# A change to a kernel

A Trainium2 kernel in Tile. Each change is traced through the code before it is run; then its result is given, and at the end why.

## The reference

~~~python
import numpy as np
import jax
import jax.numpy as jnp
def _softmax(x, axis=-1):
    return jax.nn.softmax(x, axis=axis)
def _gelu(x):
    return jax.nn.gelu(x, approximate=True)
def _silu(x):
    return jax.nn.silu(x)
def _sigmoid(x):
    return jax.nn.sigmoid(x)
def _layernorm(x, axis=-1, eps=1e-5):
    m = jnp.mean(x, axis=axis, keepdims=True)
    v = jnp.var(x, axis=axis, keepdims=True)
    return (x - m) / jnp.sqrt(v + eps)
def _scatter_add(tgt, idx, src, axis=0):
    return tgt.at[idx].add(src)
def _segment_sum(src, seg, n):
    return jax.ops.segment_sum(src, seg, n)
kernel_name = 'mk_adj_preln_d2_adj_512_aa432c'
def setup_inputs(seed: int = 0):
    np.random.seed(seed)
    _w = jnp.asarray
    def _rec_inputs():
        import jax
        import jax.numpy as jnp
        _gk = jax.random.key(seed)
        x = -0.0003929 + 0.9999 * jax.random.normal(jax.random.fold_in(_gk, 1), (32, 512, 512), jnp.float32)
        _w = (1.0 + jnp.arange(512, dtype=jnp.float32)) ** -0.5
        _w = _w / _w.mean()
        _pij = jnp.clip(0.03125 * _w[:, None] * _w[None, :], 0.0, 1.0)
        _a = jax.random.uniform(jax.random.fold_in(_gk, 2), (32, 512, 512)) < _pij
        _a = jnp.logical_or(_a, jnp.eye(512, dtype=bool))
        _af = _a.astype(jnp.float32)
        _af = _af * jax.random.uniform(jax.random.fold_in(_gk, 3), (32, 512, 512), jnp.float32, 0.05, 1)
        adj = _af
        _nm = jnp.ones((32, 512), dtype=bool)
        nodemask = jnp.where(_nm, 1.0, 0.0).astype(jnp.float32)
        return x, adj, nodemask
    x, adj, nodemask = _rec_inputs()
    def _L0_gnn_setup():
        import jax, jax.numpy as jnp
        import numpy as np
        EPS = 1e-06
        key = jax.random.key(seed)
        k1, k2, k3 = jax.random.split(key, 3)
        B, N, F, O = (8, 4096, 512, 512)
        x = jax.random.normal(k1, (B, N, F), dtype=jnp.float32)
        adj = jax.random.uniform(k2, (B, N, N), dtype=jnp.float32)
        W = jax.random.normal(k3, (O, 2 * F), dtype=jnp.float32) * (1.0 / np.sqrt(2 * F))
        return {'x': x, 'adj': adj, 'W': W}
    _L0_gnn_all = _L0_gnn_setup()
    _L0_gnn_in = {k: v for k, v in _L0_gnn_all.items() if k in ('W', )}
    del _L0_gnn_all
    def _L1_gnn_setup():
        import jax, jax.numpy as jnp
        import numpy as np
        B, N, IN_DIM, ATT_DIM = (2, 8192, 512, 512)
        key = jax.random.key(seed)
        k1, k2, k3, k4 = jax.random.split(key, 4)
        X = jax.random.normal(k1, (B, N, IN_DIM), dtype=jnp.float32)
        adj = jax.random.uniform(k2, (B, N, N), dtype=jnp.float32)
        mask = jnp.ones((B, N), dtype=jnp.float32)
        Wqk = jax.random.normal(k3, (IN_DIM, 2 * ATT_DIM), dtype=jnp.float32) / np.sqrt(IN_DIM)
        Wv = jax.random.normal(k4, (IN_DIM, IN_DIM), dtype=jnp.float32) / np.sqrt(IN_DIM)
        return {'X': X, 'adj': adj, 'mask': mask, 'Wqk': Wqk, 'Wv': Wv}
    _L1_gnn_all = _L1_gnn_setup()
    _L1_gnn_in = {k: v for k, v in _L1_gnn_all.items() if k in ('Wqk', 'Wv', )}
    del _L1_gnn_all
    return {
        "x": x,
        "adj": adj,
        "nodemask": nodemask,
        "L0_gnn_W": _L0_gnn_in["W"],
        "L1_gnn_Wqk": _L1_gnn_in["Wqk"],
        "L1_gnn_Wv": _L1_gnn_in["Wv"],
    }
def reference(x, adj, nodemask, L0_gnn_W, L1_gnn_Wqk, L1_gnn_Wv):
    import jax
    import jax.numpy as jnp
    def _L0_gnn_ref(x, adj, W):
        import jax, jax.numpy as jnp
        import numpy as np
        EPS = 1e-06
        deg = jnp.sum(adj, axis=-1, keepdims=True)
        agg = jnp.einsum('bij,bjf->bif', adj, x) / jnp.maximum(deg, EPS)
        cat = jnp.concatenate([x, agg], axis=2)
        out = jnp.einsum('bnf,of->bno', cat, W)
        return jax.nn.relu(out)
    def _L1_gnn_ref(X, adj, mask, Wqk, Wv):
        import jax, jax.numpy as jnp
        import numpy as np
        B, N, IN_DIM, ATT_DIM = (2, 8192, 512, 512)
        qk = X @ Wqk
        q, k = jnp.split(qk, 2, axis=-1)
        v = X @ Wv
        att_dim = q.shape[-1]
        inv_scale = 1.0 / jnp.sqrt(jnp.float32(att_dim))
        k_m = k * mask[:, :, None]
        agg = jnp.einsum('bij,bjd->bid', adj, k_m)
        w = inv_scale * mask * jnp.einsum('bid,bid->bi', q, agg)
        L = jax.nn.softmax(w, axis=1)[:, :, None] * v
        return L
    h = jnp.maximum(_layernorm(x, axis=-1), 0.0)
    x = x + _L0_gnn_ref(h, adj, L0_gnn_W)
    h = jnp.maximum(_layernorm(x, axis=-1), 0.0)
    x = x + _L1_gnn_ref(h, adj, nodemask, L1_gnn_Wqk, L1_gnn_Wv)
    return x
~~~

## The kernel

This version passes the check below. Parts that the changes do not touch are left out, as marked.

~~~python
import math
from contextlib import ExitStack
import concourse.bass as bass
import concourse.tile as tile
from concourse import mybir
from concourse.bass import ts
from concourse.masks import make_identity
from concourse._compat import with_exitstack
from concourse.bass_isa import ReduceOp
F32 = mybir.dt.float32
AF = mybir.ActivationFunctionType
ALU = mybir.AluOpType
AX = mybir.AxisListType
P = 128
DEG_EPS = 1e-6
LN_EPS = 1e-5
@with_exitstack
def kernel_body(
    ctx: ExitStack,
    tc: tile.TileContext,
    x: bass.AP,
    adj: bass.AP,
# ... lines 23 to 27 left out
):
    nc = tc.nc
    B, N, F = x.shape
    C = N // P
    H = F // 2
    Q = 4
    R = 32
    assert N == F == 512 and w0.shape[0] == F and wv.shape[1] == F and B > 3
    scale = 1.0 / math.sqrt(wqk.shape[1] // 2)
    const = ctx.enter_context(tc.tile_pool(name="const", bufs=1))
    big = ctx.enter_context(tc.tile_pool(name="big", bufs=1))
    small = ctx.enter_context(tc.tile_pool(name="small", bufs=2))
    dram = ctx.enter_context(tc.tile_pool(name="dram", bufs=2, space=bass.MemoryType.DRAM))
    ps_m = ctx.enter_context(tc.tile_pool(name="ps_m", bufs=6, space=bass.MemoryType.PSUM))
    ps_r = ctx.enter_context(tc.tile_pool(name="ps_r", bufs=2, space=bass.MemoryType.PSUM))
    LEFT = {1: 0, 2: 1, 3: 2, 4: 3, 5: 4, 6: 5, 7: 6}
    RIGHT = {1: 0, 2: 2, 3: 3, 4: 1, 5: 4, 6: 5, 7: 6}
    LEFT_IN = {1: 0, 2: 2, 3: 1, 4: 3, 5: 4, 6: 5, 7: 6}
    PLACE = {2: 0, 3: 1, 4: 2, 7: 3, 1: 4, 6: 5, 5: 6}
    AT = {p: j for j, p in PLACE.items()}
    ORDER = [1, 2, 6, 5, 7, 3, 4]
    def slots(tag, bufs, name, pool=None):
        return (pool or big).tile([P, 7, 2, H], F32, tag=tag, bufs=bufs, name=name)
    def block(name):
        return big.tile([P, 2, H], F32, tag="tmp", bufs=4, name=name)
    def mm_tile(name):
        return ps_m.tile([P, 2, H], F32, tag="m", name=name)
    def seed_tile(name):
        return ps_r.tile([P, 2, H], F32, tag="r", name=name)
    def add(o, a, b, on=None):
        (on or nc.vector).tensor_tensor(o, a, b, op=ALU.add)
    def sub(o, a, b, on=None):
        (on or nc.vector).tensor_tensor(o, a, b, op=ALU.subtract)
    def copy(o, i):
        nc.scalar.activation(o, i, AF.Copy)
    def left_sums(s, on=None):
        return [
            lambda: add(s(4), s(2), s(3), on), lambda: sub(s(6), s(0), s(2), on),
            lambda: sub(s(5), s(4), s(0), on), lambda: sub(s(2), s(1), s(5), on),
        ]
    def right_sums(s, on=None):
        return [
            lambda: sub(s(4), s(1), s(0), on), lambda: sub(s(6), s(3), s(1), on),
            lambda: sub(s(5), s(3), s(4), on), lambda: sub(s(1), s(2), s(5), on),
        ]
    def of(t):
        return lambda i: t[:, i]
    def block_product(k, p, lt, rt, first):
        right = rt(k)
        for rc in range(2):
            for dk in range(2):
                nc.tensor.matmul(
                    p[:, rc, :],
                    lt[:, LEFT[k], dk, ts(rc, P)],
                    right[:, dk, :],
                    start=first and rc == 0 and dk == 0,
                    stop=True,
                    skip_group_check=True,
                )
    def product(name, terms, place, finish, seed=False):
        def m(k, p, first):
            for n, (lt, rt) in enumerate(terms):
                block_product(k, p, lt, rt, first and n == 0)
                yield
        pp = mm_tile(f"pp_{name}")
        yield from m(1, pp, True)
        if seed:
            pr = seed_tile(f"pr_{name}")
            copy(pr, pp)
            pq = mm_tile(f"pq_{name}")
            yield from m(5, pq, True)
            m5 = block(f"m5_{name}")
            copy(m5, pq)
            yield from m(6, pp, False)
            c12 = place(0, 1)
            copy(c12, pp)
            yield from m(2, pr, False)
            finish(0, 0, None, pr, None)
        else:
            c11 = place(0, 0)
            copy(c11, pp)
            pr = mm_tile(f"pr_{name}")
            yield from m(2, pr, True)
            finish(0, 0, c11, pr, c11)
            yield from m(6, pp, False)
            c12 = place(0, 1)
            copy(c12, pp)
            pq = mm_tile(f"pq_{name}")
            yield from m(5, pq, True)
            m5 = block(f"m5_{name}")
            copy(m5, pq)
        yield from m(7, pp, False)
        c22 = place(1, 1)
        copy(c22, pp)
        finish(1, 1, c22, m5, c22)
        yield from m(3, pq, False)
        finish(0, 1, c12, pq, c12)
        yield from m(4, pp, False)
        finish(1, 0, None, pp, None)
    def right(t):
        return lambda k: t[:, RIGHT[k]]
    def run(phase, n, plan):
        for i in range(n):
            if phase is not None:
                next(phase)
            for f in plan.get(i, []):
                f()
        if phase is not None:
            assert next(phase, "end") == "end"
    class Later:
        def __init__(self, tiles, c):
            self.tiles, self.c = tiles, c
        def __getitem__(self, k):
            return self.tiles[self.c][k]
    class Plan(dict):
        def at(self, n, f, *args):
            self.setdefault(n, []).append(lambda: f(*args))
    def by_rows(src):
        t = src.rearrange("(q c r) f -> q r c f", q=Q, c=C)
        return [t[q] for q in range(Q)]
    def load_rows(t, src):
        for q, rows in enumerate(by_rows(src)):
            nc.sync.dma_start(out=t[q * R:(q + 1) * R, :, :], in_=rows)
    def half_tile(name):
        return big.tile([P, 2, 512], F32, tag="n", bufs=2, name=name)
    def half_rows(t, src, h):
        for q, rows in enumerate(by_rows(src)):
            nc.sync.dma_start(out=t[q * R:(q + 1) * R, :, :], in_=rows[:, 2 * h:2 * h + 2, :])
    def exchange(src, name, t=None):
        if t is None:
            t = big.tile([P, 8, P], F32, tag="s", bufs=2, name=name)
        for q in range(Q):
            nc.sync.dma_start(out=t[q * R:(q + 1) * R, :, :], in_=src[:, :, ts(q, P)].rearrange("k r j -> r k j"))
        return t
    mhalf = const.tile([P, C], F32, name="mhalf")
    nc.vector.memset(mhalf, -0.5)
    X, AT_, DEG, W, Y, H1M, H1T, U, TV = ({} for _ in range(9))
    def xu_tile(name):
        return big.tile([P, C * 512], F32, tag="xu", bufs=2, name=name)
    def room_x(b):
        t = xu_tile(f"xu_{b}")
        X[b] = t.rearrange("p (c f) -> p c f", c=C)
        U[b] = t.rearrange("p (k i f) -> p k i f", k=4, i=2)
    def load_x(b):
        room_x(b)
        load_rows(X[b], x[b])
    def norm_tiles(name):
        k = name[0]
        mv = small.tile([P, C, 2], F32, tag=f"mv{k}", name=f"mv{name}")
        rstd = small.tile([P, C], F32, tag=f"rstd{k}", name=f"rstd{name}")
        nmr = small.tile([P, C], F32, tag=f"nmr{k}", name=f"nmr{name}")
        return mv, rstd, nmr
    def statistics(src, t, c, name):
        st = small.tile([P, 6], F32, tag="st", bufs=4, name=f"st{name}_{c}")
        nc.vector.bn_stats(st, src)
        nc.vector.bn_aggr(t[0][:, c, :], st)
    def variance(t, a=0, b=C):
        mv, rstd, nmr = t
        nc.vector.tensor_scalar(rstd[:, a:b], mv[:, a:b, 1], LN_EPS, None, op0=ALU.add)
        nc.gpsimd.tensor_tensor(rstd[:, a:b], rstd[:, a:b], mhalf[:, a:b], op=ALU.pow)
    def shift(t, a=0, b=C):
        mv, rstd, nmr = t
        nc.vector.scalar_tensor_tensor(
            nmr[:, a:b], mv[:, a:b, 0], -1.0, rstd[:, a:b], op0=ALU.mult, op1=ALU.mult
        )
    def normalize(o, i, t, c):
        nc.scalar.activation(o, i, AF.Relu, scale=t[1][:, c:c + 1], bias=t[2][:, c:c + 1])
    def scratch(tag, name):
        return dram.tile([C, P, 512], F32, tag=tag, name=name)
    def halves(d):
        return d.rearrange("(h c) (q r) j -> h (c q) r j", h=2, q=Q)
    class Turned:
        def __init__(self, tag, b):
            self.d = scratch(f"d{tag}", f"d{tag}_{b}")
            self.tag, self.b = tag, b
            self.s = {}
        def read(self, h):
            self.s[h] = exchange(halves(self.d)[h], f"s{self.tag}_{self.b}_{h}")
        def turn(self, h, dst):
            o = dst[:, 2 * h:2 * h + 2, :, :].rearrange("p a b (k r) -> p k (a b) r", r=R)
            nc.vector.transpose(o, self.s.pop(h).rearrange("p k (c r) -> p k c r", r=R))
        def turn_slot(self, h, a, slot):
            o = slot.rearrange("p (b k r) -> p k b r", b=2, r=R)
            nc.vector.transpose(o, self.s[h][:, :, ts(a, 2 * R)].rearrange("p k (c r) -> p k c r", r=R))
    class FrontH:
        def __init__(self, b):
            self.b = b
            self.to = Turned("hT", b)
            self.t = norm_tiles(f"0_{b}")
            self.n = {}
        def load(self, h, t=None):
            self.n[h] = half_tile(f"n_{self.b}_{h}") if t is None else t
            half_rows(self.n[h], x[self.b], h)
        def stats(self, c):
            statistics(self.n[c // 2][:, c % 2, :], self.t, c, f"0_{self.b}")
        def write(self, c):
            v = self.n[c // 2][:, c % 2, :]
            normalize(v, v, self.t, c)
            nc.sync.dma_start(out=self.to.d[c], in_=v)
        def turn(self, h):
            self.to.turn(h, hT)
        def sums(self, i):
            left_sums(of(hT))[i]()
    class FrontA:
        def __init__(self, b):
            self.b = b
            self.to = Turned("aT", b)
            DEG[b] = small.tile([P, C], F32, tag="deg", bufs=4, name=f"deg_{b}")
            self.rdeg = small.tile([P, C], F32, tag="rdeg", name=f"rdeg_{b}")
            self.n = {}
        def load(self, h):
            self.n[h] = half_tile(f"a_{self.b}_{h}")
            half_rows(self.n[h], adj[self.b], h)
        def sum(self, c):
            v = self.n[c // 2][:, c % 2, :]
            nc.scalar.activation(v, v, AF.Copy, accum_out=DEG[self.b][:, c:c + 1])
        def degrees(self, h):
            v = DEG[self.b][:, 2 * h:2 * h + 2]
            nc.vector.tensor_scalar(v, v, DEG_EPS, None, op0=ALU.max)
            nc.vector.reciprocal(self.rdeg[:, 2 * h:2 * h + 2], v)
        def factor(self):
            W[self.b] = small.tile([P, C], F32, tag="wd", bufs=3, name=f"wd_{self.b}")
            nc.gpsimd.tensor_tensor(W[self.b], DEG[self.b], mraw[:, :, self.b], op=ALU.mult)
        def write(self, c):
            v = self.n[c // 2][:, c % 2, :]
            nc.scalar.activation(v, v, AF.Copy, scale=self.rdeg[:, c:c + 1])
            nc.sync.dma_start(out=self.to.d[c], in_=v)
        def turn(self, h):
            if h == 0:
                AT_[self.b] = slots("aT", 1, f"aT_{self.b}")
            self.to.turn(h, AT_[self.b])
        def sums(self, i):
            left_sums(of(AT_[self.b]))[i]()
    class FrontH1:
        def __init__(self, b):
            self.b = b
            self.to = Turned("h1T", b)
            self.t = norm_tiles(f"1_{b}")
            self.x1 = dram.tile([P, 2048], F32, tag="dx1", name=f"dx1_{b}")
            self.raw = {}
        def stats(self, c):
            statistics(X[self.b][:, c, :], self.t, c, f"1_{self.b}")
        def keep(self):
            nc.sync.dma_start(out=self.x1, in_=X[self.b].rearrange("p c f -> p (c f)"))
        def rows(self, c):
            return H1M[self.b][:, 2 * (c // 2):2 * (c // 2) + 2, c % 2, :]
        def write(self, c, t=None):
            if c == 0:
                H1M[self.b] = slots("yh", 1, f"h1m_{self.b}")
            self.raw[c] = self.rows(c) if t is None else t
            normalize(self.raw[c], X[self.b][:, c, :].rearrange("p (a f) -> p a f", a=2), self.t, c)
            nc.sync.dma_start(out=self.to.d[c].rearrange("p (a f) -> p a f", a=2), in_=self.raw[c])
        def mask(self, c):
            nc.scalar.activation(self.rows(c), self.raw[c], AF.Copy, scale=mraw[:, c, self.b:self.b + 1])
        def masked_sums(self, i):
            right_sums(of(H1M[self.b]))[i]()
        def turn(self, h):
            if h == 0:
                H1T[self.b] = big.tile([P, 7, 7, P], F32, tag="h1T", bufs=1, name=f"h1T_{self.b}")
            for a in range(2):
                self.to.turn_slot(h, a, H1T[self.b][:, 2 * h + a, 0:4, :].rearrange("p i f -> p (i f)"))
        def sums(self, i):
            left_sums(lambda s: H1T[self.b][:, s, 0:4, :])[i]()
        def inner_sums(self, i):
            swap = {0: 0, 1: 2, 2: 1, 3: 3, 4: 4, 5: 5, 6: 6}
            left_sums(lambda n: H1T[self.b][:, :, swap[n], :])[i]()
    class Stream:
        def __init__(self):
            self.d = dram.tile([7, P, 2, H], F32, tag="dw1", bufs=1, name="dw1")
            self.tiles = []
            self.n = 0
        def load(self):
            k = ORDER[self.n % 7]
            t = big.tile([P, 2, H], F32, tag="w1", bufs=4, name=f"w1_{self.n}")
            nc.sync.dma_start(out=t, in_=self.d[RIGHT[k]])
            self.tiles.append((k, t))
            self.n += 1
        def take(self, k):
            want, t = self.tiles.pop(0)
            assert want == k
            return t
    def into(t):
        def finish(r, c, o, p, s):
            if s is None:
                copy(t[:, 2 * r + c, :, :], p)
            else:
                add(o, p, s)
        return (lambda r, c: t[:, 2 * r + c, :, :]), finish
    def layer0_y(b):
        y = Y[b] = slots("yh", 1, f"y_{b}")
        return product(f"y_{b}", [(hT, right(w2R))], *into(y))
    def layer0_out(b, w1):
        def place(r, c):
            return block(f"o_{b}_{r}{c}")
        def finish(r, c, o, p, s):
            dst = X[b][:, 2 * r:2 * r + 2, ts(c, H)]
            if s is not None:
                add(o, p, s)
                p = o
            nc.vector.scalar_tensor_tensor(dst, p, 0.0, dst, op0=ALU.max, op1=ALU.add)
        return product(f"o_{b}", [(hT, w1), (AT_[b], right(Y[b]))], place, finish)
    def layer1_u(b):
        return product(f"u_{b}", [(AT_[b], right(H1M[b]))], *into(U[b]), seed=b + 1 == B)
    def layer1_tv(b):
        t = TV[b] = tv
        left = H1T[b]
        def m(k, banks, first):
            for half in ((2, 1), (3, 0)):
                for n in half:
                    if first:
                        banks[n] = (seed_tile if n < 2 and k != 1 else mm_tile)(f"ptv_{b}_{k}_{n}")
                    for i, p in enumerate(range(2 * n, min(2 * n + 2, 7))):
                        j = AT[p]
                        nc.tensor.matmul(
                            banks[n][:, :, ts(i, P)],
                            left[:, LEFT[k], LEFT_IN[j], :],
                            mvR[:, RIGHT[k], RIGHT[j], :, :],
                            start=first and i == 0,
                            stop=True,
                            skip_group_check=True,
                        )
                yield half
        def part(o, n):
            first = [0, 4, 8, 10][n] + (2 if n < 2 else 3) * (o % 2)
            return t[:, o // 2, :, first:first + min(2, 7 - 2 * n), :].rearrange("p w b f -> p w (b f)")
        def parts(k, banks, first, use):
            for half in m(k, banks, first):
                yield
                for n in half:
                    use(n, banks[n][:, :, 0:P * min(2, 7 - 2 * n)])
        def keep(o):
            return lambda n, p: copy(part(o, n), p)
        def plus(o):
            return lambda n, p: add(part(o, n), p, part(o, n))
        pp, pr, pq, m5 = {}, {}, {}, {}
        def keep5(n, p):
            m5[n] = block(f"m5_tv_{b}_{n}")[:, :, 0:P * min(2, 7 - 2 * n)]
            copy(m5[n], p)
        yield from parts(1, pp, True, keep(0))
# ... lines 367 to 375 left out
        def m(k, banks, first):
            for n in range(2):
                if first:
                    banks[n] = mm_tile(f"pw_{which}_{b}_{k}_{n}").rearrange("p a f -> p (a f)")
                for i, p in enumerate(range(4 * n, min(4 * n + 4, 7))):
                    j = AT[p]
                    nc.tensor.matmul(
                        banks[n][:, ts(i, P)],
                        left[:, LEFT[k], LEFT_IN[j], :],
                        mvR[:, RIGHT[k], RIGHT[j], which, :],
                        start=first and i == 0,
                        stop=True,
                        skip_group_check=True,
                    )
                yield n
        def part(o, n):
            rows = t[:, o // 2, which]
            if n == 0:
                return rows[:, 0:8, :].rearrange("p (n c i) f -> p n c i f", n=2, c=2)[:, :, o % 2]
            return rows[:, 8 + 3 * (o % 2):11 + 3 * (o % 2), :]
        def like(n, p):
            if n == 0:
                return p.rearrange("p (n i f) -> p n i f", n=2, i=2)
            return p[:, 0:3 * P].rearrange("p (i f) -> p i f", f=P)
        def parts(k, banks, first, use):
            for n in m(k, banks, first):
                yield
                use(n, like(n, banks[n]))
        def keep(o):
            return lambda n, p: copy(part(o, n), p)
        def plus(o):
            return lambda n, p: add(part(o, n), p, part(o, n))
        pp, pr, pq, m5 = {}, {}, {}, {}
        def keep5(n, p):
            m5[n] = like(n, block(f"m5_w_{which}_{b}_{n}").rearrange("p a f -> p (a f)"))
            copy(m5[n], p)
# ... lines 412 to 418 left out
    def whole(b, which):
        lt = H1T[b][:, :, 0:4, :].rearrange("p s (d r) f -> p s d (r f)", d=2)
        def rt(k):
            return mvR[:, RIGHT[k], 0:4, which, :].rearrange("p (d e) f -> p d e f", d=2)
        return lt, rt
    def layer1_t(b):
        t = TV[b] = tv
        def rows(r, c):
            return t[:, r, 0, 0:8, :].rearrange("p (a i) f -> p a i f", a=2)[:, :, 2 * c:2 * c + 2, :]
        def finish(r, c, o, p, s):
            p = p.rearrange("p a (i f) -> p a i f", i=2)
            if s is None:
                copy(rows(r, c), p)
            else:
                add(rows(r, c), p, s.rearrange("p a (i f) -> p a i f", i=2))
        return product(f"t_{b}", [whole(b, 0)], lambda r, c: rows(r, c).rearrange("p a i f -> p a (i f)"), finish, seed=True)
    def layer1_v(b, post):
        lt, rt = whole(b, 1)
        pp = mm_tile(f"pp_v_{b}")
# ... lines 438 to 441 left out
        pq = mm_tile(f"pq_v_{b}")
        block_product(5, pq, lt, rt, True)
        yield
        m5 = block(f"m5_v_{b}")
# ... lines 446 to 448 left out
        c12 = block(f"c12_v_{b}")
# ... lines 450 to 468 left out
    class Post:
        def __init__(self, b, f1):
            self.b, self.f1 = b, f1
            self.acc = small.tile([P, C], F32, tag="acc", name=f"acc_{b}")
            self.w = small.tile([P, C], F32, tag="w", name=f"w_{b}")
            self.e = small.tile([P, C], F32, tag="e", name=f"e_{b}")
            self.sm = small.tile([P, C], F32, tag="sm", name=f"sm_{b}")
            for n in ("top", "gtop", "ntop", "es", "gs", "rs"):
                setattr(self, n, small.tile([P, 1], F32, tag=n, name=f"{n}_{b}"))
            self.n = {}
        def recombine(self, i, rows, which, on=None):
            def s(j):
                p = PLACE[j]
                first, step = (4 + p, 3) if p >= 4 else (4 * (p // 2) + p % 2, 2)
                t = TV[self.b][:, :, which, first:first + step + 1:step, :]
                return t if rows is None else t[:, rows]
            o, x1, x2 = [(2, 1, 2), (1, 1, 6), (5, 1, 5), (3, 5, 3), (6, 1, 7), (7, 5, 7), (4, 6, 4)][i]
            add(s(o), s(x1), s(x2), on)
        def row(self, c, which):
            return TV[self.b][:, c // 2, which, 4 * (c % 2):4 * (c % 2) + 4, :].rearrange("p i f -> p (i f)")
        def dot(self, c):
            v = self.row(c, 0).rearrange("p (a f) -> p a f", a=2)
            u = U[self.b][:, 2 * (c // 2):2 * (c // 2) + 2, c % 2, :]
            nc.vector.scalar_tensor_tensor(
                v, v, 1.0, u, op0=ALU.mult, op1=ALU.mult, accum_out=self.acc[:, c:c + 1]
            )
        def scores(self):
            nc.vector.tensor_tensor(self.w, self.acc, W[self.b], op=ALU.mult)
            nc.vector.tensor_reduce(self.top, self.w, AX.X, ALU.max)
        def maximum(self):
            nc.gpsimd.partition_all_reduce(self.gtop, self.top, channels=P, reduce_op=ReduceOp.max)
        def shift(self):
            nc.vector.tensor_scalar(self.ntop, self.gtop, -1.0, None, op0=ALU.mult)
        def exponents(self):
            nc.scalar.activation(self.e, self.w, AF.Exp, bias=self.ntop)
        def row_sum(self):
            nc.vector.tensor_reduce(self.es, self.e, AX.X, ALU.add)
            nc.gpsimd.partition_all_reduce(self.gs, self.es, channels=P, reduce_op=ReduceOp.add)
        def weights(self):
            nc.vector.reciprocal(self.rs, self.gs)
            nc.vector.tensor_scalar(self.sm, self.e, self.rs, None, op0=ALU.mult)
        def apply(self, c):
            v = self.row(c, 1)
            nc.scalar.activation(v, v, AF.Copy, scale=self.sm[:, c:c + 1])
        def half(self, h):
            return TV[self.b][:, h, 1, 0:8, :].rearrange("p i f -> p (i f)")
        def add_x1(self, h):
            nc.gpsimd.dma_start(out=self.half(h), in_=self.f1.x1[:, ts(h, 1024)], accum_op=ALU.add)
        def load_x1(self):
            self.o = xu_tile(f"out_{self.b}").rearrange("p (c f) -> p c f", c=C)
            nc.sync.dma_start(out=self.o.rearrange("p c f -> p (c f)"), in_=self.f1.x1)
        def plus(self, r, c, v):
            for a in range(2):
                o = self.o[:, 2 * r + a, ts(c, H)]
                nc.vector.scalar_tensor_tensor(
                    o, v[:, a, :], self.sm[:, 2 * r + a:2 * r + a + 1], o, op0=ALU.mult, op1=ALU.add
                )
        def store_block(self, r, c):
            for q, dst in enumerate(by_rows(out[self.b])):
                (nc.scalar if q % 2 else nc.sync).dma_start(
                    out=dst[:, 2 * r:2 * r + 2, ts(c, H)], in_=self.o[q * R:(q + 1) * R, 2 * r:2 * r + 2, ts(c, H)]
                )
        def store(self, h):
            v = self.half(h).rearrange("p (c f) -> p c f", c=2)
            for q, dst in enumerate(by_rows(out[self.b])):
                nc.sync.dma_start(out=dst[:, 2 * h:2 * h + 2, :], in_=v[q * R:(q + 1) * R])
    wide = const.tile([P, 14, 2, H], F32, name="wide")
    w2R, hT = wide[:, 0:7], wide[:, 7:14]
    tv = const.tile([P, 2, 2, 14, P], F32, name="tv")
    def weight_source(src):
        return src.rearrange("(k r) j -> k r j", r=R)
    def turn_right(t, h, k, dst):
        nc.vector.transpose(
            dst[:, 2 * k + h, :, :].rearrange("p b (k r) -> p k b r", r=R),
            t[:, :, ts(k, 2 * R)].rearrange("p k (c r) -> p k c r", r=R),
        )
    def turn_rows(t, h, dst, ordered):
        t = t.rearrange("p k (a r) -> p k a r", r=R)
        if ordered:
            for q in range(2):
                o = dst.rearrange("p a (c q r) -> p q c a r", c=C, q=Q)[:, 2 * h + q]
                nc.vector.transpose(o, t[:, q * 4:(q + 1) * 4, :, :])
        else:
            nc.vector.transpose(dst[:, :, ts(h, H)].rearrange("p a (k r) -> p k a r", r=R), t)
    mraw = const.tile([P, C, B], F32, name="mraw")
    def in_order(t):
        return t.rearrange("p (c q r) -> p q c r", c=C, q=Q)
    def natural(t):
        return t.rearrange("p (q c r) -> p q c r", c=C, q=Q)
    held = {}
    def turn_chunk(src, c, name):
        p = held[name, c] = mm_tile(f"{name}_{c}").rearrange("p a f -> p (a f)")
        for k in range(C):
            nc.tensor.transpose(p[:, ts(k, P)], src[:, ts(k, P)], held["identity"])
    def keep_chunk(dst, c, name, by=copy):
        by(
            dst[:, 2 * (c // 2):2 * (c // 2) + 2, :, ts(c % 2, P)],
            held.pop((name, c)).rearrange("p (a b i) -> p a b i", a=2, b=2),
        )
    FH, FA, F1 = {}, {}, {}
    stream = Stream()
    mv_shape = [P, 7, 7, 2, P]
    def mv_tile(name):
        return big.tile(mv_shape, F32, tag="mv", bufs=1, name=name)
    def chain(p, f, n):
        def write(c):
            f.write(c, block(f"h1_{f.b}_{c}"))
        p.at(n(2), f.keep)
        p.at(n(0), f.stats, 2)
        p.at(n(0), shift, f.t, 0, 2)
        p.at(n(0), write, 0)
        p.at(n(1), f.stats, 3)
        p.at(n(1), variance, f.t, 2, 4)
        p.at(n(1), write, 1)
        p.at(n(2), shift, f.t, 2, 4)
        p.at(n(2), f.mask, 0)
        p.at(n(2), f.mask, 1)
        p.at(n(3), write, 2)
        p.at(n(4), write, 3)
        p.at(n(4), f.mask, 2)
        p.at(n(5), f.masked_sums, 0)
        p.at(n(5), f.mask, 3)
    def start():
        late = big.tile([P, 7, 7, P], F32, tag="h1T", bufs=1, name="late").rearrange("p s i f -> p (s i f)")
        identity = held["identity"] = late[:, 5120:5248]
        make_identity(nc, identity)
        still = late[:, 5248:5248 + 512]
        nc.vector.memset(still, 0.0)
        room_x(0)
        s2 = []
        for h in range(2):
            half_rows(X[0][:, 2 * h:2 * h + 2, :], x[0], h)
            s2.append(exchange(weight_source(w0[:, F:2 * F])[8 * h:8 * h + 8], f"sw2_{h}"))
        fa = FA[0] = FrontA(0)
        fa.load(0)
        fa.load(1)
        room = mv_tile("room").rearrange("p s i a f -> p (s i a f)")
        def rows16(n):
            return room[:, n:n + 2048].rearrange("p (k f) -> p k f", f=P)
        w1R = room[:, 0:3584].rearrange("p (s b f) -> p s b f", s=7, b=2)
        s1 = exchange(weight_source(w0[:, 0:F]), "sw1", rows16(3584))
        fh = FH[1] = FrontH(1)
        for h in range(2):
            fh.load(h, room[:, 9728 + 1024 * h:9728 + 1024 * (h + 1)].rearrange("p (c f) -> p c f", c=2))
        sq = exchange(weight_source(wqk[:, 0:F]), "swq", rows16(5632))
        sk = exchange(weight_source(wqk[:, F:2 * F]), "swk", rows16(7680))
        wqT = late[:, 0:2048].rearrange("p (c f) -> p c f", c=C)
        wkT = late[:, 2048:4096].rearrange("p (c f) -> p c f", c=C)
        mask_sb, mask_by = late[:B, 4096:4608], late[:B, 4608:5120]
        nc.sync.dma_start(out=mask_sb, in_=nodemask)
        wvN = xu_tile("wvN").rearrange("p (c f) -> p c f", c=C)
        load_rows(wvN, wv)
        spare = mm_tile("spare").rearrange("p a f -> p (a f)")
        for n in range(9):
            nc.tensor.matmul(spare, still[:, 0:P], still, start=True, stop=True)
        t = norm_tiles("0_0")
        h0 = hT
        def chunk(c):
            return block(f"h_{c}").rearrange("p a f -> p (a f)")
        v = {}
        def normal(c):
            v[c] = chunk(c)
            nc.scalar.activation(
                in_order(v[c]), natural(X[0][:, c, :]), AF.Relu, scale=t[1][:, c:c + 1], bias=t[2][:, c:c + 1]
            )
        statistics(X[0][:, 0, :], t, 0, "0_0")
        statistics(X[0][:, 1, :], t, 1, "0_0")
        variance(t, 0, 2)
        for k in range(2):
            turn_right(s2[0], 0, k, w2R)
        shift(t, 0, 2)
        for c in range(2):
            normal(c)
            turn_chunk(v[c], c, "h")
        statistics(X[0][:, 2, :], t, 2, "0_0")
        statistics(X[0][:, 3, :], t, 3, "0_0")
        variance(t, 2, 4)
        keep_chunk(h0, 0, "h")
        keep_chunk(h0, 1, "h", nc.vector.tensor_copy)
        shift(t, 2, 4)
        for k in range(2):
            turn_right(s2[1], 1, k, w2R)
        r2, l0 = right_sums(of(w2R)), left_sums(of(h0))
        a0 = AT_[0] = slots("aT", 1, "aT_0")
        rows = {}
        def scale_a(c):
            rows[c] = block(f"a_{c}").rearrange("p a f -> p (a f)")
            nc.scalar.activation(
                in_order(rows[c]), natural(fa.n[c // 2][:, c % 2, :]), AF.Copy, scale=fa.rdeg[:, c:c + 1]
            )
        p = Plan()
        p.at(0, normal, 2)
        p.at(0, normal, 3)
        p.at(0, r2[0])
        p.at(0, r2[2])
        for c in range(2, 4):
            p.at(0, turn_chunk, Later(v, c), c, "h")
            p.at(0, keep_chunk, h0, c, "h", copy if c == 2 else nc.vector.tensor_copy)
        p.at(0, l0[0])
        p.at(0, l0[2])
        for f in (r2[1], l0[1], r2[3], l0[3]):
            p.at(1, f)
        p.at(1, fa.sum, 0)
        p.at(1, fa.sum, 1)
        p.at(2, fa.degrees, 0)
        p.at(2, fa.sum, 2)
        p.at(2, fa.sum, 3)
        p.at(3, fa.degrees, 1)
        r1 = right_sums(of(w1R))
        for h in range(2):
            for k in range(2):
                p.at(4 + h, turn_right, s1[:, 8 * h:8 * h + 8], h, k, w1R)
                p.at(6, r1[2 * h + k])
        p.at(3, scale_a, 0)
        p.at(3, scale_a, 1)
        p.at(4, scale_a, 2)
        p.at(4, turn_chunk, Later(rows, 0), 0, "a")
        p.at(5, keep_chunk, a0, 0, "a")
        p.at(5, turn_chunk, Later(rows, 1), 1, "a")
        p.at(5, scale_a, 3)
        p.at(6, keep_chunk, a0, 1, "a")
        p.at(6, turn_chunk, Later(rows, 2), 2, "a")
        run(layer0_y(0), 7, p)
        for f in right_sums(of(Y[0])):
            f()
        fb = FA[1] = FrontA(1)
        p = Plan()
        p.at(0, keep_chunk, a0, 2, "a")
        p.at(0, turn_chunk, Later(rows, 3), 3, "a")
        p.at(1, keep_chunk, a0, 3, "a")
        p.at(1, fb.load, 0)
        p.at(2, fb.load, 1)
        la = left_sums(of(a0))
        for k in range(4):
            p.at(2 + k // 2, la[k])
        for c in range(C):
            p.at(3 + c, fh.stats, c)
            p.at(7 + c, fh.write, c)
        p.at(6, variance, fh.t)
        p[7].insert(0, lambda: shift(fh.t))
        p.at(7, lambda: nc.sync.dma_start(out=stream.d.rearrange("s p b f -> p s (b f)"), in_=w1R.rearrange("p s b f -> p s (b f)")))
        for c in range(C):
            p.at([9, 10, 12, 13][c], fb.sum, c)
        p.at(11, fb.degrees, 0)
        p.at(12, fb.write, 0)
        p.at(13, fb.write, 1)
        p.at(7, turn_rows, sq[:, 0:8], 0, wqT, True)
        p.at(8, turn_rows, sq[:, 8:16], 1, wqT, True)
        p.at(9, turn_rows, sk[:, 0:8], 0, wkT, False)
        p.at(10, turn_rows, sk[:, 8:16], 1, wkT, False)
        p.at(10, fh.to.read, 0)
        p.at(11, fh.to.read, 1)
        def mask_order():
            nc.vector.tensor_copy(in_order(mask_by), natural(mask_sb))
        def mask_turn():
            m = held["pmk"] = mm_tile("pmk").rearrange("p a f -> p (a f)")[:, 0:C * B].rearrange("p (c b) -> p c b", c=C)
            for c in range(C):
                nc.tensor.transpose(m[:, c, :], mask_by[:, ts(c, P)], identity[:B, :B])
        def mask_keep():
            copy(mraw, held["pmk"])
        p.at(8, mask_order)
        f = F1[0] = FrontH1(0)
        p.at(12, f.stats, 0)
        p.at(12, f.stats, 1)
        p.at(13, variance, f.t, 0, 2)
        run(layer0_out(0, right(w1R)), 14, p)
        mv = mv_tile("mv")
        p = Plan()
        def multiply(d):
            m = held["m", d] = mm_tile(f"pm_{d}")
            for a in range(C):
                nc.tensor.matmul(
                    m.rearrange("p a f -> p (a f)"), wqT[:, a, ts(d, P)], wkT[:, a, :],
                    start=(a == 0), stop=(a == C - 1),
                )
        def place(d, which, src):
            nc.scalar.activation(
                mv[:, 2 * (d // 2):2 * (d // 2) + 2, 2 * (d % 2):2 * (d % 2) + 2, which, :],
                src.rearrange("p (a b f) -> p a b f", a=2, b=2), AF.Copy, scale=1.0 if which else scale,
            )
        def outer(s):
            return mv[:, s, 0:4, :, :].rearrange("p i a f -> p (i a f)")
        def inner(s):
            return mv[:, :, s, :, :].rearrange("p s a f -> p s (a f)")
        p.at(2, mask_turn)
        p.at(4, mask_keep)
        for d in range(C):
            p.at(3 * d, multiply, d)
            p.at(3 * d + 3, lambda d=d: place(d, 0, held["m", d].rearrange("p a f -> p (a f)")))
        chain(p, f, lambda k: 2 * k)
        p.at(1, fh.turn, 0)
        p.at(1, fb.degrees, 1)
        p.at(5, fh.turn, 1)
        for k in range(4):
            p.at(6 + k, fh.sums, k)
        for k in range(3):
            p.at(13, f.masked_sums, k + 1)
        p.at(12, f.to.read, 0)
        p.at(13, f.to.read, 1)
        FH[2] = FrontH(2)
        p.at(13, FH[2].load, 0)
        run(None, 14, p)
        values = [lambda d=d: place(d, 1, wvN[:, d, :]) for d in range(C)]
        return [right_sums(outer)[k] for k in range(4)] + [right_sums(inner)[k] for k in range(4)], mv, values
    engines = {
        mybir.EngineType.PE, mybir.EngineType.Activation, mybir.EngineType.DVE, mybir.EngineType.SP,
        mybir.EngineType.Pool,
    }
    with tc.manual_schedule(engines=engines):
        weights, mvR, values = start()
        post = None
        for i in range(B):
# ... lines 781 to 784 left out
            if i > 0:
                p = Plan()
                for n in range(3):
                    p.at(2 * n + 1, stream.load)
                right_y = right_sums(of(Y[i]))
                p.at(0, right_y[0])
                p.at(0, right_y[2])
                for k in (1, 3):
                    p.at(2 + 2 * (k // 2), FA[i].sums, k)
                    p.at(2 + 2 * (k // 2), right_y[k])
                if i == 1:
                    fa = FA[2]
                    for h in range(2):
                        for c in range(2):
                            p.at([2, 3, 6, 7][2 * h + c], fa.sum, 2 * h + c)
                            p.at(8 + 2 * h + c, fa.write, 2 * h + c)
                        p.at([5, 8][h], fa.degrees, h)
                    for k, g in enumerate(weights[6:]):
                        p.at(5 + 2 * k, g)
                    FH[3] = FrontH(3)
                    p.at(12, FH[3].load, 0)
                    p.at(13, FH[3].load, 1)
                f1 = F1[i - 1]
                for k in range(4):
                    p.at(k // 2, f1.sums, k)
# ... lines 810 to 818 left out
                if 1 < i and i + 2 < B:
                    fh = FH[i + 2]
                    late = i == 2
                    if late:
                        p.at(3, fh.load, 0)
                        p.at(5, fh.load, 1)
                    for c in range(C):
                        p.at((6 if late else 3) + c, fh.stats, c)
                        p.at([11, 12, 13, 13][c] if late else 10 + c, fh.write, c)
                    p.at(9 if late else 7, variance, fh.t)
                    p.at(10 if late else 9, shift, fh.t)
                if more:
                    th = FH[i + 1]
                    p.at(6 if i == 2 else 4, th.to.read, 1)
                    p.at(11, th.turn, 0)
                if 1 < i and i + 2 < B:
                    fa = FA[i + 2] = FrontA(i + 2)
                    p.at(12, fa.load, 0)
                p.at(12, f.stats, 0)
                p.at(12, f.stats, 1)
                p.at(13, variance, f.t, 0, 2)
                run(layer0_out(i, stream.take), 14, p)
                post = Post(i - 1, F1[i - 1])
                p = Plan()
                p.at(0, f.stats, 2)
                p.at(0, shift, f.t, 0, 2)
                p.at(0, f.stats, 3)
                p.at(1, variance, f.t, 2, 4)
                if last:
                    p.at(1, FA[i].factor)
                p.at(3, shift, f.t, 2, 4)
                for c in range(C):
                    p.at([2, 3, 5, 6][c], f.write, c)
                    p.at(8 + c, f.mask, c)
                p.at(1, f.keep)
                for k in range(4):
                    p.at([10, 12, 12, 12][k], f.masked_sums, k)
                if 1 < i and i + 2 < B:
                    p.at(1, fa.load, 1)
                    for h in range(2):
                        for c in range(2):
                            p.at(4 + 4 * h + 2 * c, fa.sum, 2 * h + c)
                        p.at(8 + 4 * h, fa.degrees, h)
                if i == 1:
                    fa = FA[3] = FrontA(3)
                    p.at(11, fa.load, 0)
                    p.at(13, fa.load, 1)
                    fh = FH[3]
                    for c in range(C):
                        p.at(4 + c, fh.stats, c)
                        p.at(9 + c, fh.write, c)
                    p.at(7, variance, fh.t)
                    p[9].insert(0, lambda t=fh.t: shift(t))
                if more:
                    p.at(3, th.turn, 1)
                    for k in range(4):
                        p.at(5 + k // 2, th.sums, k)
                p.at(8, f.to.read, 0)
                p.at(9, f.to.read, 1)
                if not last:
                    for k in range(7):
# ... lines 880 to 901 left out
            if i == 0:
                fh = FH[2]
                p[0].insert(0, lambda: FA[1].write(2))
                p[0].insert(1, lambda: FA[1].write(3))
                p.at(1, fh.load, 1)
                for k in range(4):
                    p.at([5, 5, 5, 6][k], weights[k])
                for c in range(C):
                    p.at(3 + c, fh.stats, c)
                p.at(6, variance, fh.t)
                for d in range(C):
                    p.at(1 + d, values[d])
            elif more:
# ... lines 915 to 920 left out
                if i == 1:
                    for c in range(C):
                        p.at(3 + c, fa.sum, c)
                    p.at(5, fa.degrees, 0)
                elif i + 2 < B:
                    for c in range(C):
                        p.at(c, fa.write, c)
                if 1 < i and i + 3 < B:
                    FH[i + 3] = FrontH(i + 3)
                    p.at(6, FH[i + 3].load, 0)
            else:
                p.at(0, f.turn, 0)
                p.at(1, post.shift)
# ... lines 934 to 937 left out
                for k in range(4):
                    p.at(2 + k // 2, f.sums, k)
                p.at(3, lambda: add(mvR[:, :, 1], mvR[:, :, 4], mvR[:, :, 0]))
                for k in range(4):
                    p.at(5 + k // 2, post.recombine, k, None, 1)
            run(layer1_u(i), 7, p)
            if more:
                p = Plan()
                fb = FA[i + 1]
                p.at(2, fb.turn, 0)
                p.at(3, fb.turn, 1)
                p.at(4, fb.sums, 0)
                p.at(4, fb.sums, 2)
                p.at(1, load_x, i + 1)
                if i + 2 < B:
                    p.at(5, FH[i + 2].to.read, 0)
                if i > 0:
                    p.at(0, post.shift)
                    p.at(1, post.exponents)
                    p.at(2, post.row_sum)
                    p.at(4, post.weights)
                    for k in range(7):
                        p.at(3 + k // 2, post.recombine, k, None, 1)
                p.at(2, FA[i].factor)
                if i == 0:
                    p.at(0, shift, fh.t)
                    for c in range(C):
                        p.at([4, 4, 5, 6][c], fh.write, c)
                    for k in range(2):
                        p.at(5 + k, weights[4 + k])
                    FA[2] = FrontA(2)
                    p.at(6, FA[2].load, 0)
                    p.at(6, FA[2].load, 1)
                elif i == 1:
                    p.at(0, fa.degrees, 1)
                    for c in range(C):
                        p.at(2 + c, fa.write, c)
                    FH[4] = FrontH(4)
                elif i + 3 < B:
                    p.at(0, FH[i + 3].load, 1)
                run(layer0_y(i + 1), 7, p)
        final = Post(B - 1, F1[B - 1])
        p = Plan()
        for k in range(4, 7):
            p.at(k - 3, post.recombine, k, None, 1)
        final.load_x1()
        for c in range(C):
            p.at(2 + c, post.apply, c)
        p.at(3, post.add_x1, 0)
        p.at(5, post.add_x1, 1)
        p.at(6, final.dot, 0)
        p.at(6, final.dot, 1)
        run(layer1_t(B - 1), 7, p)
# ... lines 991 to 1002 left out
_INS = ['x', 'adj', 'nodemask', 'L0_gnn_W', 'L1_gnn_Wqk', 'L1_gnn_Wv']
_OUTS = [((32, 512, 512), 'float32')]
def kernel(**inputs):
# ... lines 1006 to 1009 left out
    from concourse.bass_utils import run_bass_kernel_spmd as _run
    nc = _bacc.Bacc("TRN2", target_bir_lowering=False, num_devices=1)
    arrays, args = {}, []
    for name in _INS:
        a = _np.ascontiguousarray(inputs[name])
        arrays[f"in_{name}_dram"] = a
        args.append(nc.dram_tensor(f"in_{name}_dram", a.shape, _mybir.dt.from_np(a.dtype), kind="ExternalInput").ap())
    for i, (shape, dtype) in enumerate(_OUTS):
        dt = _mybir.dt.from_np(_np.dtype(dtype))
        args.append(nc.dram_tensor(f"out_{i}_dram", shape, dt, kind="ExternalOutput").ap())
# ... lines 1020 to 1025 left out
~~~

## The check

Each version is built for the chip and then run in the instruction-level simulator with its race detector on. The run must end, and the outputs must be finite and agree with the reference within bounds. A version can fail by a data race, a semaphore race, a deadlock, NaN or inf, wrong values, a read of memory that it has not written, or a refusal by the build. The simulator fills memory that was never written with NaN and refuses most reads of bytes that still belong to an earlier tile. Tile gives a tile its slot at its first write; tiles of one tag take their slots in the order in which the code first writes them, while other ready work may be reordered; a deadlock over slots is found when the kernel is built. The race detector takes semaphore waits and drains, with what follows from them, as order. Queue order serves between TensorE's matmuls and transposes, except in the row-tile case below; on another engine it does not order a compute instruction's write after an earlier compute instruction's read, whatever the distance. It also counts as data races, when nothing orders them, two engines on one PSUM bank and 32-partition quadrant, reads included; two matmuls from different row tiles of one tiling mode into one bank and quadrant; and two Pool instructions in which different Q7 cores both read or both write the same 16 partitions, the cores being counted from each operand's start partition. A wait on an engine's compute instruction covers its earlier compute instructions. Most reads of SBUF or PSUM bytes last written under another tensor's name are refused, padding included.

## Change 1, to the kernel above

~~~diff
--- before.py
+++ after.py
@@ -84,7 +84,7 @@
                     stop=True,
                     skip_group_check=True,
                 )
-    def product(name, terms, place, finish, seed=False):
+    def product(name, terms, place, finish, seed=False, sooner=False):
         def m(k, p, first):
             for n, (lt, rt) in enumerate(terms):
                 block_product(k, p, lt, rt, first and n == 0)
@@ -109,13 +109,16 @@
             pr = mm_tile(f"pr_{name}")
             yield from m(2, pr, True)
             finish(0, 0, c11, pr, c11)
-            yield from m(6, pp, False)
-            c12 = place(0, 1)
-            copy(c12, pp)
-            pq = mm_tile(f"pq_{name}")
-            yield from m(5, pq, True)
-            m5 = block(f"m5_{name}")
-            copy(m5, pq)
+            for k in (5, 6) if sooner else (6, 5):
+                if k == 6:
+                    yield from m(6, pp, False)
+                    c12 = place(0, 1)
+                    copy(c12, pp)
+                else:
+                    pq = mm_tile(f"pq_{name}")
+                    yield from m(5, pq, True)
+                    m5 = block(f"m5_{name}")
+                    copy(m5, pq)
         yield from m(7, pp, False)
         c22 = place(1, 1)
         copy(c22, pp)
@@ -185,6 +188,15 @@
         mv, rstd, nmr = t
         nc.vector.tensor_scalar(rstd[:, a:b], mv[:, a:b, 1], LN_EPS, None, op0=ALU.add)
         nc.gpsimd.tensor_tensor(rstd[:, a:b], rstd[:, a:b], mhalf[:, a:b], op=ALU.pow)
+    def first_variance(t):
+        mv, rstd, nmr = t
+        v, y, r = [small.tile([P, 2], F32, tag=n, name=n) for n in ("first_v", "first_y", "first_r")]
+        nc.vector.tensor_scalar(v, mv[:, 0:2, 1], LN_EPS, None, op0=ALU.add)
+        nc.scalar.activation(y, v, AF.Sqrt)
+        nc.vector.reciprocal(y, y)
+        nc.vector.scalar_tensor_tensor(r, y, -0.5, y, op0=ALU.mult, op1=ALU.mult)
+        nc.vector.tensor_tensor(r, r, v, op=ALU.mult)
+        nc.vector.scalar_tensor_tensor(rstd[:, 0:2], r, 1.5, y, op0=ALU.add, op1=ALU.mult)
     def shift(t, a=0, b=C):
         mv, rstd, nmr = t
         nc.vector.scalar_tensor_tensor(
@@ -315,7 +327,7 @@
         return (lambda r, c: t[:, 2 * r + c, :, :]), finish
     def layer0_y(b):
         y = Y[b] = slots("yh", 1, f"y_{b}")
-        return product(f"y_{b}", [(hT, right(w2R))], *into(y))
+        return product(f"y_{b}", [(hT, right(w2R))], *into(y), sooner=b == 0)
     def layer0_out(b, w1):
         def place(r, c):
             return block(f"o_{b}_{r}{c}")
@@ -598,6 +610,7 @@
         s2 = []
         for h in range(2):
             half_rows(X[0][:, 2 * h:2 * h + 2, :], x[0], h)
+        for h in range(2):
             s2.append(exchange(weight_source(w0[:, F:2 * F])[8 * h:8 * h + 8], f"sw2_{h}"))
         fa = FA[0] = FrontA(0)
         fa.load(0)
@@ -618,8 +631,9 @@
         nc.sync.dma_start(out=mask_sb, in_=nodemask)
         wvN = xu_tile("wvN").rearrange("p (c f) -> p c f", c=C)
         load_rows(wvN, wv)
+        nc.scalar.activation(still[:, 0:1], still[:, 1:2], AF.Sqrt)
         spare = mm_tile("spare").rearrange("p a f -> p (a f)")
-        for n in range(9):
+        for n in range(7):
             nc.tensor.matmul(spare, still[:, 0:P], still, start=True, stop=True)
         t = norm_tiles("0_0")
         h0 = hT
@@ -633,19 +647,19 @@
             )
         statistics(X[0][:, 0, :], t, 0, "0_0")
         statistics(X[0][:, 1, :], t, 1, "0_0")
-        variance(t, 0, 2)
-        for k in range(2):
-            turn_right(s2[0], 0, k, w2R)
+        first_variance(t)
         shift(t, 0, 2)
         for c in range(2):
             normal(c)
             turn_chunk(v[c], c, "h")
+        for c in range(2):
+            keep_chunk(h0, c, "h")
         statistics(X[0][:, 2, :], t, 2, "0_0")
         statistics(X[0][:, 3, :], t, 3, "0_0")
         variance(t, 2, 4)
-        keep_chunk(h0, 0, "h")
-        keep_chunk(h0, 1, "h", nc.vector.tensor_copy)
+        turn_right(s2[0], 0, 0, w2R)
         shift(t, 2, 4)
+        turn_right(s2[0], 0, 1, w2R)
         for k in range(2):
             turn_right(s2[1], 1, k, w2R)
         r2, l0 = right_sums(of(w2R)), left_sums(of(h0))
@@ -660,11 +674,11 @@
         p.at(0, normal, 2)
         p.at(0, normal, 3)
         p.at(0, r2[0])
-        p.at(0, r2[2])
         for c in range(2, 4):
             p.at(0, turn_chunk, Later(v, c), c, "h")
             p.at(0, keep_chunk, h0, c, "h", copy if c == 2 else nc.vector.tensor_copy)
         p.at(0, l0[0])
+        p.at(0, r2[2])
         p.at(0, l0[2])
         for f in (r2[1], l0[1], r2[3], l0[3]):
             p.at(1, f)
@@ -708,9 +722,9 @@
         p[7].insert(0, lambda: shift(fh.t))
         p.at(7, lambda: nc.sync.dma_start(out=stream.d.rearrange("s p b f -> p s (b f)"), in_=w1R.rearrange("p s b f -> p s (b f)")))
         for c in range(C):
-            p.at([9, 10, 12, 13][c], fb.sum, c)
-        p.at(11, fb.degrees, 0)
-        p.at(12, fb.write, 0)
+            p.at(10 + c, fb.sum, c)
+        p.at(12, fb.degrees, 0)
+        p.at(13, fb.write, 0)
         p.at(13, fb.write, 1)
         p.at(7, turn_rows, sq[:, 0:8], 0, wqT, True)
         p.at(8, turn_rows, sq[:, 8:16], 1, wqT, True)
@@ -794,6 +808,7 @@
                     p.at(2 + 2 * (k // 2), right_y[k])
                 if i == 1:
                     fa = FA[2]
+                    p.at(3, fa.load, 1)
                     for h in range(2):
                         for c in range(2):
                             p.at([2, 3, 6, 7][2 * h + c], fa.sum, 2 * h + c)
@@ -829,7 +844,7 @@
                     p.at(10 if late else 9, shift, fh.t)
                 if more:
                     th = FH[i + 1]
-                    p.at(6 if i == 2 else 4, th.to.read, 1)
+                    p.at(6 if i < 3 else 4, th.to.read, 1)
                     p.at(11, th.turn, 0)
                 if 1 < i and i + 2 < B:
                     fa = FA[i + 2] = FrontA(i + 2)
@@ -962,12 +977,11 @@
                 if i == 0:
                     p.at(0, shift, fh.t)
                     for c in range(C):
-                        p.at([4, 4, 5, 6][c], fh.write, c)
+                        p.at(5 + c // 2, fh.write, c)
                     for k in range(2):
                         p.at(5 + k, weights[4 + k])
                     FA[2] = FrontA(2)
                     p.at(6, FA[2].load, 0)
-                    p.at(6, FA[2].load, 1)
                 elif i == 1:
                     p.at(0, fa.degrees, 1)
                     for c in range(C):
~~~

### Trace

1. The hunks in order:
   - `product` gains `sooner`, which swaps products 5 and 6; it touches `pp`, `pq`, `c12`, `m5`.
   - `first_variance` is new: three `small` tags of [P,2], an ACT Sqrt and DVE steps, writing `rstd[:, 0:2]`.
   - `layer0_y` uses `sooner` for b = 0.
   - In `start`, the x halves load before the `sw2` exchanges.
   - A Sqrt is issued on `still`, and the spare matmuls go from 9 to 7.
   - The first chunk work is reordered: both `keep_chunk` calls on ACT, `turn_right` later.
   - `r2[2]` moves behind `l0[0]`.
   - `fb.sum` moves to 10..13, `degrees(0)` to 12, `write(0)` to 13.
   - `FA[2].load(1)` moves from `layer0_y(1)` step 6 to `layer0_out(1)` step 3 (tag `n`).
   - `th.to.read(1)` moves from 4 to 6 for i = 1.
   - At i = 0, in the `layer0_y(1)` plan, `fh.write` moves from steps 4,4,5,6 to 5,5,6,6 (DRAM scratch `dhT`).

2. Does `sooner` read a slot before its sum? `run` calls `next` and then plan i, so trip 0 issues M1, trip 1 M2, trip 2 M5, trip 3 M6, trip 4 M7, trip 5 M3 and trip 6 M4. M5 reads left 4 and right 4, made by `l0[0]` and `r2[0]` in plan 0. M6 reads slots 5, made by `r2[2]` and `l0[2]` in plan 0. M7 reads slots 6 from plan 1. M3's left 2 and M4's right 1 are rewritten in plan 1. `r2[2]` still follows `r2[0]`. All operands exist.

3. Are the sums in the banks the same? `pp` gets M1, M6, M7, M4; `c12` is copied after M6. `pq` gets M5 with start, is copied to `m5`, then gets M3. Seven yields remain, and `pp` and `pq` are separate 2 KiB banks. The order of first writes under tag `m` is unchanged: pr, pq, a_0. The values agree.

4. Can tag `tmp` (4 slots) lock up? First writes are now h_0..h_3, then m5 at trip 3, a_0 and a_1 in plan 3, a_2 in plan 4, a_3 in plan 5. The tile a_3 can take m5's slot, last read by `finish(1, 1, c22, m5, c22)` in trip 5, ahead of plan 5. That DVE add needs the ACT copies of `m5` and `c22`, both issued before `scale_a(3)`. No cycle.

5. `first_variance`: v = var + eps, y = 1/sqrt(v), r = -0.5·y·y·v, rstd = (r + 1.5)·y. This is one Newton step for v^-0.5. Every operand is fp32 in SBUF and written before use; `rstd[:, 2:4]` still comes from `variance(t, 2, 4)`. Sqrt is a ScalarE function, and the Trainium skill (ScalarE: Activation LUTs) says a compiler pass places the table loads. The numbers hold.

6. Space is tight.
   - Const: 28672 + 28672 + 512 + 32 = 57888.
   - Big: 14336 + 14336 + 8192 + 25088 + 16384 + 8192 + 8192 + 50176 + 8192 = 153088.
   - Small: 45 old buffers padded to 32 bytes = 1440, and the new ones 6·32 = 192.
   - Total: 212608, against about 212,800.

   It fits by about 200 bytes on the printed lines.

7. The Sqrt on `still` reads column 1, which the memset made 0, and writes sqrt(0) = 0 to column 0. The matmuls read it afterwards. Seven matmuls instead of nine into `spare` leave nothing that is read. Harmless.

8. Reordered start: M1 reads hT slot 0 and w2R slot 0. `keep_chunk` 0 and 1 fill hT slots 0 and 1; `turn_right(s2[0], 0, 0)` and `(…, 0, 1)` fill w2R slots 0 and 2, all before `run`. The two `s` slots keep their order, sw2_0 then sw2_1. Nothing is read early.

9. `fb`: sums 0 and 1 at steps 10 and 11 precede `degrees(0)` at 12, and the writes of chunks 0 and 1 are at 13. `FH[2].load(0)`, which needs a_1_0's slot, comes in the next plan's step 13. Good.

10. `FA[2].load(1)` at step 3 of `layer0_out(1)`: the sums of chunks 2 and 3 are at 6 and 7. Tag `n` goes n_2_0, n_2_1, a_2_0, a_2_1, n_3_0 (step 12), n_3_1 (13), with `fa.write` at 8..11. The order is sound on the printed lines.

11. `fh.write` at i = 0: who reads `dhT` of b = 2, and when? The same plan holds `p.at(5, FH[i + 2].to.read, 0)`, which at i = 0 is `FH[2].to.read(0)`. Here `fh` is `FH[2]`, so the scratch is one and the same. `Plan.at` appends, and the read is registered before the `if i == 0:` block. Before the change, step 4 held writes 0 and 1, and step 5 held read(0) and write(2). Now step 5 holds read(0), then write(0), then write(1), and step 6 holds writes 2 and 3.

12. What does read(0) touch? `halves` is `"(h c) (q r) j -> h (c q) r j"` with h = 2, so half 0 is chunks 0 and 1 of `self.d`. Those bytes are written only by `nc.sync.dma_start(out=self.to.d[c], in_=v)` in `write(0)` and `write(1)`. Could a dependency move the read behind them? The dependencies follow the order of the code, and `manual_schedule` names SP, so the exchange is traced ahead of both writes and gets no wait on them. No earlier call writes `dhT_2`: at i = 0 the preceding plan has only `fh.stats` and `variance`.

13. The exchange therefore reads a DRAM tile that has had no write. Later `th.turn(0)` would transpose that data into hT for batch 2, so it is not a dead read.

14. `th.to.read(1)` at step 6 for i = 1 follows all four writes and precedes `turn(1)` in the later plan, so it closes.

15. Weighing: the reordered products, the Newton step and the `n` tag close. The read of `dhT_2` half 0 before its writes is certain on every schedule. The expected failure is a read of memory never written; a build refusal is the lesser possibility.

Verdict before the run: it reads memory that it has not written, or goes out of bounds (chance of passing: 3 in 100).

### Result

The version produced NaN or inf.

~~~text
NonfiniteError: dhT_2_480 has 32768 nan elements, 100%
~~~

## Trying a fix

Step 11 found it: `dhT_2_480` is `FH[2]`'s scratch, and 32768 = 8·32·128 is one quarter of `read(0)`, all unwritten. A repair must order `read(0)` behind writes 0 and 1; moving only that read keeps the change's 5, 5, 6, 6. The other printed reads follow their writes.

~~~diff
--- before.py
+++ after.py
@@ -966,5 +966,5 @@
                 p.at(1, load_x, i + 1)
                 if i + 2 < B:
-                    p.at(5, FH[i + 2].to.read, 0)
+                    p.at(6 if i == 0 else 5, FH[i + 2].to.read, 0)
                 if i > 0:
                     p.at(0, post.shift)
~~~

At i = 0 the read now opens step 6, behind writes 0 and 1 of step 5, so the exchange waits for both chunks. It stays ahead of `th.to.read(1)` in `layer0_out(1)`, so the printed order of tag `s` holds, and no space is added. `FA[2].load(0)` still closes step 6. The remaining risk is a fault that the NaN hid, in the space margin of about 200 bytes, which the build seems to have accepted, or in a left-out line. Chance of passing: 88 in 100.

The patched version passed the check.

The run confirms that at i = 0 writes 0 and 1 now precede the read, and that neither the space margin nor any left-out line hides a further fault that the check sees; the patched version was not run on a chip. The patch cures the fault and keeps every hunk. It gives up one step of room for the exchange. Putting writes 0 and 1 back at step 4 should also serve, at the cost of most of that hunk; this was not run.

## Why change 1 failed

Tile takes dependencies from the order of the code, in keeping with the passing run, and inside one step that order is the order of the `p.at` calls, unless an `insert` puts work in front. The old list `[4, 4, 5, 6]` protected the read by putting writes 0 and 1 a whole step ahead of it.

A chip would be harmed, though this is not run: `th.turn(0)` would put stale DRAM data into `hT` for batch 2. The Trainium skill on DMA requires a wait on the writing DMA before a dependent read is issued, and here the read is even issued first.

The trace in hindsight. Steps 11 to 13 decided the case: append order within step 5, the chunks of half 0, and the live use by `turn(0)`. The trace expected a failure by a read of unwritten memory; the message reports the NaN which that read met.

Step 12 is false in "the preceding plan has only `fh.stats` and `variance`": for `fh` that plan also holds `p.at(1, fh.load, 1)`. The load does not touch `dhT_2`, so the finding stands.

The result settles step 15's doubt about a build refusal: the program was built and ran. The space sum of step 6 recounts to 212608 bytes, about 200 below the limit of about 212,800. The patched version keeps the reordered products, the Newton step and the moved load, and its passing run contradicts nothing that steps 2 to 10 concluded about them.

To carry over. When a step number in an append-ordered plan is moved, check that each write is still issued ahead of its reader. Where the two share a step, compare the order of the `p.at` calls for that step, and check which chunks the reader covers.
